# A change to a kernel

A Trainium2 kernel in raw Bass. Each change is traced through the code before it is run; then its result is given, and at the end why.

## The inputs

From the reference program:

~~~python
kernel_name = 'mk_xattn_seq_d1_seqx_r2_d6ad87'
~~~

The reference program's inputs, by name, type and shape:

~~~text
x: float32 [4, 2048, 640]
ctx_2048: float32 [4, 77, 1024]
fside_S_0: float32 [2048]
L0_xattn_W_q: float32 [640, 640]
L0_xattn_W_k: float32 [1024, 640]
L0_xattn_W_v: float32 [1024, 640]
L0_xattn_W_k_ip: float32 [1024, 640]
L0_xattn_W_v_ip: float32 [1024, 640]
L0_xattn_W_out: float32 [640, 640]
L0_xattn_b_out: float32 [640]
~~~

## The kernel

This version passes the check below. Parts that the changes do not touch are left out, as marked.

~~~python
from contextlib import ExitStack
import concourse.bass as bass
from concourse import mybir
F32 = mybir.dt.float32
F32R = mybir.dt.float32r
F16 = mybir.dt.float16
I32 = mybir.dt.int32
ALU = mybir.AluOpType
ACT = mybir.ActivationFunctionType
AX = mybir.AxisListType
RMAX = bass.bass_isa.ReduceOp.max
HEADS = 20
N_IP = 4
SEM_SCALE = 0.5
EPS = 1e-12
HG = 4
SUB = 4
TILE = 512
# ... lines 19 to 23 left out
def xattn_kernel(nc, x, ctx_in, mask, W_q, W_k, W_v, W_kip, W_vip, W_out, b_out, out):
    B, S, C = x.shape
    T_ALL, E = ctx_in.shape[1:]
    T = T_ALL - N_IP
    DH = C // HEADS
    P = 128
    CC = C // P
    EC = E // P
    NI = S // TILE
    SLOTS = NI * CC
    GK = HG * T_ALL
    XW = T + N_IP + 1 + DH
    COL_G, COL_ONE, COL_V = T, T + N_IP, T + N_IP + 1
    SPLIT = P - T
    IPR = HEADS * N_IP
    HALF = C // 2
    SCALE = float(DH) ** -0.5
    kt_d = nc.dram_tensor("kt_d", (B, CC, 2, P, T_ALL), F32, kind="Internal").ap()
    x_d = nc.dram_tensor("x_d", (B, 2, P, HEADS, XW), F16, kind="Internal").ap()
    vw_d = nc.dram_tensor("vw_d", (B, IPR + 1, 2, C), F32, kind="Internal").ap()
    top = ExitStack()
    with top:
        def tensors(stack):
            def sb(name, shape, dt):
                return stack.enter_context(nc.sbuf_tensor(name, shape, dt))
            return sb
        sb = tensors(top)
        def psum(name, dt=F32, cols=512):
            return top.enter_context(nc.psum_tensor(name, [P, cols], dt))
        def sem(name):
            return top.enter_context(nc.semaphore(name))
        ps_S = [psum("ps_S0"), psum("ps_S1")]
        ps_U = [psum("ps_U0"), psum("ps_U1")]
        ps_Q = psum("ps_Q")
        ps_M = psum("ps_M")
        ps_O = psum("ps_O")
        ps_PT = psum("ps_PT", F16, 1024)
        ident = sb("ident", [P, P], F32)
        ident16 = sb("ident16", [P, P], F16)
        wq = [sb("wq_hi", [P, CC, C], F32R), sb("wq_lo", [P, CC, C], F32R)]
        wo = [sb("wo_hi", [P, CC, C], F32R), sb("wo_lo", [P, CC, C], F32R)]
# ... lines 65 to 70 stand in the diff
    P, B, S, C, E, T, T_ALL, CC, EC = (g[k] for k in "P B S C E T T_ALL CC EC".split())
    XW, COL_G, COL_ONE, COL_V, IPR, HALF, DH, SPLIT = (
        g[k] for k in "XW COL_G COL_ONE COL_V IPR HALF DH SPLIT".split())
# ... lines 74 to 80 stand in the diff
    with stack:
        def sb(name, shape, dt):
            return stack.enter_context(nc.sbuf_tensor(name, shape, dt))
        def sem(name):
            return stack.enter_context(nc.semaphore(name))
        w_k = sb("w_k", [P, EC, C], F32)
        w_v = sb("w_v", [P, EC, C], F32)
        w_ip = sb("w_ip", [P, EC, C], F32)
        w_raw = sb("w_raw", [P, CC, C], F32)
# ... lines 90 to 126 stand in the diff
        with nc.Block() as block:
            @block.sync
            def _(sp):
                sp.dma_start(ctx_sb[:], ctx_in.rearrange("b t e -> t b e")).then_inc(ld_ctx, 16)
                sp.dma_start(w_k[:], g["W_k"].rearrange("(c p) n -> p c n", p=P)).then_inc(ld_wk, 16)
                sp.dma_start(w_ip[:], g["W_kip"].rearrange("(c p) n -> p c n", p=P)).then_inc(ld_wkip, 16)
                sp.dma_start(w_raw[:], g["W_q"].rearrange("(c p) n -> p c n", p=P)).then_inc(ld_wq, 16)
                sp.dma_start(w_v[:], g["W_v"].rearrange("(c p) n -> p c n", p=P)).then_inc(ld_wv, 16)
                sp.dma_start(mask_sb[:], g["mask"].rearrange("(k p) -> p k", p=P),
# ... lines 136 to 142 stand in the diff
                sp.wait_ge(k_hi, 2 * CC)
                sp.wait_ge(k_lo, 2 * CC)
# ... lines 145 to 169 stand in the diff
                nc.gpsimd.memset(ident[:], 0.0).then_inc(zeroed, 1)
                nc.gpsimd.memset(ident16[:], 0.0).then_inc(zeroed, 1)
                pool.wait_ge(zeroed, 2)
                for one in (ident, ident16):
                    nc.gpsimd.affine_select(out=one[:], in_=one[:], compare_op=ALU.not_equal, fill=1.0, base=0,
                                            pattern=[[-1, P]], channel_multiplier=1).then_inc(made_ident, 1)
                nc.gpsimd.memset(vip_bd[:], 0.0).then_inc(bd_zero, 1)
                for k in range(2):
                    pool.wait_ge(local_max, k + 1)
                    nc.gpsimd.partition_all_reduce(amax[:, 2 + k:3 + k], amax[:, k:k + 1], P, RMAX).then_inc(all_max, 1)
            @block.scalar
            def _(act):
                for b in range(B):
                    act.dma_start(ipn[b * N_IP:(b + 1) * N_IP, :], ctx_in[b, T:T_ALL, :]).then_inc(ld_ip, 16)
                for c in range(0, EC, 2):
                    act.wait_ge(tr_ready, c + 1)
                    nc.scalar.activation(ctxT[:, c].rearrange("p b t -> p (b t)"),
                                         ps_S[0][:, 0:B * T_ALL], ACT.Copy).then_inc(tr_even, 1)
                act.wait_ge(ld_ip, 16 * B)
                nc.scalar.activation(squares, ipn[:], ACT.Square, accum_out=ss[0:N16, 0:1]).then_inc(sq_ready, 1)
                for c in range(CC):
                    act.wait_ge(k_ready, c + 1)
                    psk = ps_U[c % 2]
                    nc.scalar.activation(kt[0][:, c, :, 0:T], psk[:, 0:B * T].rearrange("p (b t) -> p b t", b=B),
                                         ACT.Copy).then_inc(k_hi, 1)
                    nc.scalar.activation(kt[0][:, c, :, T:T_ALL],
                                         psk[:, B * T:B * T_ALL].rearrange("p (b n) -> p b n", b=B),
                                         ACT.Copy).then_inc(k_hi, 1)
# ... lines 198 to 236 stand in the diff
                def link(ins):
                    chain[0] += 1
                    ins.then_inc(dve, 1)
                    v.wait_ge(dve, chain[0])
                nc.vector.memset(kg16[:, :, 1, :], 0.0).then_inc(dve, 1)
                nc.vector.memset(kg16[:, :, 0, T_ALL:T_ALL + 1], 1.0).then_inc(dve, 1)
                chain[0] += 2
                link(nc.vector.memset(amax[:], 0.0))
                for c in range(1, EC, 2):
# ... lines 246 to 251 stand in the diff
                link(nc.vector.tensor_scalar(y.bitcast(I32), sq.bitcast(I32), -0.5, RSQRT_MAGIC, ALU.mult, ALU.add))
                for _ in range(4):
                    link(nc.vector.tensor_tensor(t, y, y, ALU.mult))
                    link(nc.vector.scalar_tensor_tensor(out=t, in0=t, scalar=-0.5, in1=sq, op0=ALU.mult, op1=ALU.mult))
                    link(nc.vector.scalar_tensor_tensor(out=y, in0=t, scalar=1.5, in1=y, op0=ALU.add, op1=ALU.mult))
                link(nc.vector.tensor_scalar(y, y, 1.0 / EPS, None, ALU.min))
                nc.vector.tensor_scalar(ipn[:], ipn[:], y, None, ALU.mult).then_inc(ipn_ready, 1)
                def key_lo(c):
                    v.wait_ge(k_hi, 2 * c + 2)
                    for s0, s1, t0, t1 in ((0, B * T, 0, T), (B * T, B * T_ALL, T, T_ALL)):
                        nc.vector.tensor_tensor(kt[1][:, c, :, t0:t1],
                                                ps_U[c % 2][:, s0:s1].rearrange("p (b t) -> p b t", b=B),
                                                kt[0][:, c, :, t0:t1].bitcast(F32), ALU.subtract).then_inc(k_lo, 1)
                key_lo(0)
                link(nc.vector.tensor_reduce(amax[0:T_ALL, 4:5], ctx_sb[:].rearrange("t b e -> t (b e)"), AX.X, ALU.max,
                                             apply_absolute_value=True))
                nc.vector.tensor_copy(amax[0:T_ALL, 0:1], amax[0:T_ALL, 4:5]).then_inc(local_max, 1)
                key_lo(1)
                v.wait_ge(wq_hi, 1)
                nc.vector.tensor_tensor(wq[1][:], w_raw[:], wq[0][:].bitcast(F32), ALU.subtract).then_inc(wq_lo, 1)
# ... lines 272 to 278 stand in the diff
                                             ALU.bitwise_and))
                link(nc.vector.reciprocal(ss[:, 6:7], ss[:, 4:5]))
# ... lines 281 to 288 stand in the diff
                v.wait_ge(kg_read, B)
                columns = ((0, T, ss[0:T, 8:9]), (T, T_ALL, ss[0:T, 9:10]))
                for c0, c1, sc in columns:
                    nc.vector.tensor_scalar(kg16[:, :, 0, c0:c1], kg_raw[:, :, c0:c1], sc, None,
                                            ALU.mult).then_inc(kg16_hi, 1)
                v.wait_ge(kg16_hi, 2)
                for c0, c1, sc in columns:
                    last = nc.vector.scalar_tensor_tensor(out=kg16[:, :, 1, c0:c1], in0=kg_raw[:, :, c0:c1],
                                                          scalar=sc, in1=kg16[:, :, 0, c0:c1],
# ... lines 298 to 326 stand in the diff
                link(nc.vector.tensor_scalar(ss[:, 5:6], amax[:, 3:4], 1e-30, None, ALU.max))
                link(nc.vector.tensor_scalar(ss[:, 5:6].bitcast(I32), ss[:, 5:6].bitcast(I32), 0x7F800000, None,
                                             ALU.bitwise_and))
                link(nc.vector.reciprocal(ss[:, 7:8], ss[:, 5:6]))
                nc.vector.tensor_scalar(ss[:, 10:11], ss[:, 7:8], float(2 ** 14), None, ALU.mult).then_inc(scaled, 1)
                link(nc.vector.tensor_scalar(inv_sv, ss[:, 5:6], float(2 ** -14), None, ALU.mult))
# ... lines 333 to 350 stand in the diff
                pe.wait_ge(ld_ctx, 16)
                for c in range(EC):
                    if c >= 2:
                        pe.wait_ge(tr_even if c % 2 == 0 else tr_odd, c // 2)
                    for b in range(B):
                        last = nc.tensor.transpose(ps_S[c % 2][:, b * T_ALL:(b + 1) * T_ALL],
                                                   ctx_sb[:, b, c * P:(c + 1) * P], ident[0:T_ALL, 0:T_ALL])
# ... lines 358 to 396 stand in the diff
                    if m >= 2:
                        pe.wait_ge(vt_read, m - 1)
                    for c in range(EC):
                        last = nc.tensor.matmul(ps_vt[m % 2][:, 0:B * T].rearrange("p (b t) -> p b t", b=B),
# ... lines 401 to 425 stand in the diff
    def has(self, n):
        return not (self.first and n < 0) and not (self.last and n >= 0)
    def count(self, per_batch, n):
        return self.b * per_batch + n
def main_loop(nc, top, g):
    P, B, S, C, T, T_ALL, CC = (g[k] for k in "P B S C T T_ALL CC".split())
    XW, COL_G, COL_ONE, COL_V, IPR, HALF, DH, SPLIT = (
        g[k] for k in "XW COL_G COL_ONE COL_V IPR HALF DH SPLIT".split())
    NI, SLOTS, GK, SCALE = (g[k] for k in "NI SLOTS GK SCALE".split())
    ps_S, ps_U, ps_Q, ps_M, ps_O, ps_PT = (g[k] for k in "ps_S ps_U ps_Q ps_M ps_O ps_PT".split())
    ident, ident16, wq, wo, mask_sb, inv_sv, inv_eps = (
        g[k] for k in "ident ident16 wq wo mask_sb inv_sv inv_eps".split())
    kt_d, x_d, vw_d, x, out = (g[k] for k in "kt_d x_d vw_d x out".split())
# ... lines 439 to 441 left out
    X_RING = NI
    assert NI == 4 and SLOTS % 4 == 0 and SLOTS % AT_RING == 0
    LT, LU = 2, 3
    PASSES = ((0, 0), (0, 1), (1, 0))
    STACK = (P, 2 * T - SPLIT)
    LO_B, HI, LO_A = 0, T - SPLIT, 2 * T - SPLIT
    Q_MMS = [(c, a, m) for c in range(CC) for a, m in PASSES]
    O_MMS = [(k, a, m) for k in range(CC + 1) for a, m in PASSES]
    Q_PARTS = 3
    Q_PIECE, O_PIECE = len(Q_MMS) // Q_PARTS, len(O_MMS) // 2
    def sb(name, shape, dt):
        return top.enter_context(nc.sbuf_tensor(name, shape, dt))
    def sem(name):
        return top.enter_context(nc.semaphore(name))
# ... lines 456 to 462 stand in the diff
    bias = [sb(f"bias{i}", [P, HG], F32) for i in range(2)]
    s_ip = [sb(f"s_ip{i}", [P, SUB * HG, N_IP], F32) for i in range(SIP_RING)]
    pr = [sb(f"pr{i}", [P, HG, T], F32) for i in range(P_RING)]
    ph = [sb(f"ph{i}", [P, HG, 2 * T], F16) for i in range(2)]
    pts = [sb(f"pts{i}", [P, HG, 2, P], F16) for i in range(2)]
    n2 = [sb(f"n2_{i}", [P, SUB * HG], F32) for i in range(2)]
    nd = [sb(f"nd{i}", [P, SUB * HG, N_IP + 1], F32) for i in range(2)]
    rd = [sb(f"rd{i}", [P, SUB * HG], F32) for i in range(2)]
    attn = [sb(f"attn{i}", [P, SUB, HG, DH], F32) for i in range(2)]
    aT = [[sb(f"aT{r}_{k}", [P, TILE], F32R) for k in range(2)] for r in range(AT_RING)]
    pip = sb("pip", [P, SUB, IPR + 1], F32)
    pipT = [sb(f"pipT{k}", [IPR + 1, TILE], F32R) for k in range(2)]
    NH = SUB * HG
    n2h, y, yt, rde, w_sem, fmx, se, three_halves = (
# ... lines 477 to 483 stand in the diff
    vw_loaded, cleared = sem("vw_loaded"), sem("cleared")
    xT_ready, xT_hi, xT_lo = sem("xT_ready"), sem("xT_hi_done"), sem("xT_lo_done")
    q_ready, q_hi, q_lo = sem("q_ready"), sem("q_hi_done"), sem("q_lo_done")
    s_ready, max_done, s_read, bias_ready = sem("s_ready"), sem("max_done"), sem("s_read"), sem("bias_ready")
    p_ready, ph_ready, pl_ready = sem("p_ready"), sem("ph_ready"), sem("pl_ready")
    pt_ready, pts_ready = sem("pt_ready"), sem("pts_ready")
    u_ready, nd_done, prod_done, rd_done, n2_done, attn_ready = (
        sem(n) for n in "u_ready nd_done prod_done rd_done n2_done attn_ready".split())
    aT_ready, aT_hi, aT_lo = sem("aT_ready"), sem("aT_hi_done"), sem("aT_lo_done")
    n2h_done, y0_ready, newton_step, y_ready = (sem(n) for n in "n2h_done y0_ready newton_step y_ready".split())
    rde_done, f_step, f_ready, ef_ready, se_done, rs_ready, mask_done, pip_ready = (
        sem(n) for n in "rde_done f_step f_ready ef_ready se_done rs_ready mask_done pip_ready".split())
    pT_ready, pT_hi, pT_lo = sem("pT_ready"), sem("pT_hi_done"), sem("pT_lo_done")
    o_ready, o_added = sem("o_ready"), sem("o_added")
# ... lines 498 to 501 left out
    OUT_AT = {(6, 3): (0, 0), (7, 0): (0, 1), (7, 1): (1, 0), (7, 2): (1, 1), (8, 0): (2, 0), (8, 1): (2, 1),
              (8, 2): (3, 0), (8, 3): (3, 1), (9, 0): (4, 0), (9, 2): (4, 1), (9, 3): (5, 0), (10, 0): (5, 1),
              (10, 2): (6, 0), (10, 3): (6, 1), (11, 0): (7, 0), (11, 1): (7, 1)}
    STORE_AT = {(7, 3): 0, (9, 0): 1, (10, 1): 2, (11, 2): 3}
    XT_AT = {(2, 3): (0, "M"), (3, 0): (1, "M"), (3, 1): (2, "Q"), (3, 2): (3, "M"), (3, 3): (4, "Q")}
    FIRST, LAST, TAIL = -4, SLOTS - 4, 7
# ... lines 508 to 515 stand in the diff
                todo.append(("q", slot + ahead, 0, part, "Q"))
        for back in range(3):
            if w.has(i - back) and (k + CC * back, s) in OUT_AT:
# ... lines 519 to 527 stand in the diff
    def before(slot, s):
        return (slot, s - 1) if s else (slot - 1, SUB - 1)
# ... lines 530 to 536 stand in the diff
                "out": (o_added, w.count(NI * OUTS, OUTS * i + c + 1))}[kind]
    def user_before(w, slot, s, entry):
        at = extras(w, slot, s)
        at = at[:at.index(entry)]
        for _ in range(UNITS):
# ... lines 542 to 547 left out
    def steps(w):
        for slot in range(FIRST, TAIL if w.last else LAST):
            for s in range(SUB):
                yield SUB * slot + s, slot, s
    with nc.Block() as block:
        @block.sync
        def _(sp):
            def turn(w):
                def rows(dram, i):
# ... lines 557 to 563 stand in the diff
                    if s == 0 and FIRST <= slot < FIRST + CC and not w.last:
                        kg = slot - FIRST
                        if w.first and kg == 0:
                            sp.wait_ge(cleared, 3)
                        if w.has(SUB * slot - 1):
                            sp.wait_ge(s_ready, w.count(UNITS, SUB * slot))
# ... lines 570 to 574 left out
                    if s == 0 and FIRST < slot <= FIRST + CC and not w.last:
                        kg = slot - FIRST - 1
                        if w.has(SUB * (slot - 1) - 1):
                            sp.wait_ge(u_ready, w.count(UNITS, SUB * (slot - 1)))
                        for tile, rows_used in enumerate(STACK):
                            sp.dma_start(xm[0:rows_used, tile, kg * HG:(kg + 1) * HG, :],
                                         x_d[bass.ds(w.b, 1)].rearrange("a k p h w -> (a k) p h w")
                                         [tile, 0:rows_used, kg * HG:(kg + 1) * HG, :]).then_inc(xm_loaded[kg], 16)
                    if s == 2 and slot == 6 and not w.last:
                        if w.has(-1):
                            sp.wait_ge(o_ready, w.count(NI * OUTS, 0))
                        sp.dma_start(vw[:].bitcast(F32),
                                     vw_d[bass.ds(w.b, 1)].rearrange("a r k c -> (a r) k c")).then_inc(vw_loaded, 16)
                    for back in (1, 2):
                        if w.has(i - back) and (k + CC * back, s) in STORE_AT:
                            j, q = i - back, STORE_AT[k + CC * back, s]
                            sp.wait_ge(o_added, w.count(NI * OUTS, OUTS * j + 2 * q + 2))
                            sp.dma_start(rows(out, j)[:, q], x_in[j % X_RING][:, q, :]).then_inc(x_stored[j % X_RING], 16)
# ... lines 593 to 596 left out
            for r in range(X_RING):
                sp.wait_ge(x_stored[r], 16 * SUB * B)
        @block.scalar
        def _(act):
            def turn(w):
                for t, slot, s in steps(w):
                    u = t - 1
                    if w.has(u):
# ... lines 605 to 608 left out
                        nc.scalar.activation(ph[u % 2][:, :, HI:LO_A], pr[u % P_RING][:], ACT.Copy).then_inc(ph_ready, 1)
                    for kind, i, c, _, m in finished(w, slot, s):
                        if kind == "x":
                            act.wait_ge(xT_ready, w.count(SLOTS, CC * i + c + 1))
                            if w.has(i - 1):
                                part = Q_MMS.index((c, *PASSES[-1])) // Q_PIECE
                                act.wait_ge(q_ready, w.count(Q_PARTS * SLOTS, Q_PARTS * (CC * i - 1) + part + 1))
                            nc.scalar.activation(xT[0][:, c, :], bank[m][:], ACT.Copy).then_inc(xT_hi, 1)
                        elif kind == "q":
                            act.wait_ge(q_ready, w.count(Q_PARTS * SLOTS, Q_PARTS * (i + 1)))
                            if w.has(i - 2):
                                act.wait_ge(s_ready, w.count(UNITS, SUB * (i - 1)))
                            nc.scalar.activation(qT[i % 2][0][:], ps_Q[:], ACT.Copy).then_inc(q_hi, 1)
                        elif kind == "attn":
# ... lines 623 to 625 left out
                            nc.scalar.activation(aT[i % AT_RING][0][:], ps_M[:], ACT.Copy, scale=inv_sv).then_inc(aT_hi, 1)
                        elif kind == "ip":
# ... lines 628 to 630 left out
                            nc.scalar.activation(pipT[0][:], ps_M[0:IPR + 1, :], ACT.Copy).then_inc(pT_hi, 1)
# ... lines 632 to 638 left out
                    if w.has(u):
# ... lines 640 to 642 left out
                        nc.scalar.activation(pts[u % 2][:].rearrange("t h k p -> t (h k p)"), ps_PT[:],
                                             ACT.Copy).then_inc(pts_ready, 1)
# ... lines 645 to 658 left out
        def _(pool):
# ... lines 660 to 664 left out
            LINKS = 4 * NEWTON - 1
            def turn(w):
                for t, slot, s in steps(w):
                    u = t - 1
                    if w.has(u):
# ... lines 670 to 672 left out
                        for col, t0, t1 in ((LO_A, 0, SPLIT), (LO_B, SPLIT, T)):
                            nc.gpsimd.tensor_tensor(ph[u % 2][:, :, col:col + t1 - t0], pr[u % P_RING][:, :, t0:t1],
                                                    ph[u % 2][:, :, HI + t0:HI + t1], ALU.subtract).then_inc(pl_ready, 1)
                    n = slot - 1
                    if s == 3 and w.has(n):
                        pool.wait_ge(y0_ready, w.count(SLOTS, n + 1))
                        link = LINKS * n
                        for it in range(NEWTON):
                            nc.gpsimd.tensor_tensor(yt[:], y[:], y[:], ALU.mult).then_inc(newton_step, 1)
                            pool.wait_ge(newton_step, w.count(LINKS * SLOTS, link + 1))
                            nc.gpsimd.tensor_tensor(yt[:], yt[:], n2h[:], ALU.mult).then_inc(newton_step, 1)
                            pool.wait_ge(newton_step, w.count(LINKS * SLOTS, link + 2))
                            nc.gpsimd.tensor_tensor(yt[:], three_halves[:], yt[:], ALU.subtract).then_inc(newton_step, 1)
                            pool.wait_ge(newton_step, w.count(LINKS * SLOTS, link + 3))
                            step = nc.gpsimd.tensor_tensor(y[:], y[:], yt[:], ALU.mult)
                            if it < NEWTON - 1:
                                step.then_inc(newton_step, 1)
                                pool.wait_ge(newton_step, w.count(LINKS * SLOTS, link + 4))
# ... lines 691 to 715 left out
        def _(v):
            def lo_part(dst, src, hi, hi_done, n, signal):
                v.wait_ge(hi_done, n)
                nc.vector.tensor_tensor(dst, src, hi.bitcast(F32), ALU.subtract).then_inc(signal, 1)
            def turn(w):
                def f_link(n, k):
                    v.wait_ge(f_step, w.count(4 * SLOTS, 4 * n + k))
                for t, slot, s in steps(w):
                    for kind, i, c, _, m in finished(w, slot, s):
                        if kind == "out":
                            v.wait_ge(o_ready, w.count(NI * OUTS, OUTS * i + c + 1))
                            half = x_in[i % X_RING][:, c // 2, (c % 2) * HALF:(c % 2 + 1) * HALF]
                            nc.vector.tensor_tensor(half, bank[m][:, 0:HALF], half, ALU.add).then_inc(o_added, 1)
# ... lines 729 to 826 left out
        def _(pe):
            def turn(w):
                for t, slot, s in steps(w):
# ... lines 830 to 868 left out
                    for entry in extras(w, slot, s):
                        kind, i, c, part, m = entry
# ... lines 871 to 903 left out
                        elif kind == "out":
                            q, h = divmod(c, 2)
                            cols = slice(h * HALF, (h + 1) * HALF)
# ... lines 907 to 927 left out
def kernel(**inputs):
# ... lines 929 to 934 left out
    for name in _INS:
        a = _np.ascontiguousarray(inputs[name])
        arrays[f"in_{name}_dram"] = a
        args.append(nc.dram_tensor(f"in_{name}_dram", a.shape, _mybir.dt.from_np(a.dtype), kind="ExternalInput").ap())
    args.append(nc.dram_tensor("out_0_dram", inputs["x"].shape, _mybir.dt.float32, kind="ExternalOutput").ap())
# ... lines 940 to 942 left out
~~~

## The check

Each version is built for the chip and then run in the instruction-level simulator with its race detector on. The run must end, and the outputs must be finite and agree with the reference within bounds. A version can fail by a data race, a semaphore race, a deadlock, NaN or inf, wrong values, a read of memory that it has not written, or a refusal by the build. The simulator fills memory that was never written with NaN and refuses most reads of bytes that still belong to an earlier tile. The race detector takes semaphore waits and drains, with what follows from them, as order. Queue order serves between TensorE's matmuls and transposes, except in the row-tile case below; on another engine it does not order a compute instruction's write after an earlier compute instruction's read, whatever the distance. It also counts as data races, when nothing orders them, two engines on one PSUM bank and 32-partition quadrant, reads included; two matmuls from different row tiles of one tiling mode into one bank and quadrant; and two Pool instructions in which different Q7 cores both read or both write the same 16 partitions, the cores being counted from each operand's start partition. A wait on an engine's compute instruction covers its earlier compute instructions. Most reads of SBUF or PSUM bytes last written under another tensor's name are refused, padding included.

## Change 1, to the kernel above

~~~diff
--- before.py
+++ after.py
@@ -65,6 +65,8 @@
         mask_sb = sb("mask_sb", [P, S // P], F32)
         inv = sb("inv", [P, 2], F32)
         inv_sv, inv_eps = inv[:, 0:1], inv[:, 1:2]
+        x_in0 = sb("x_in0", [P, SUB, C], F32)
+        x_loaded0 = sem("x_loaded0")
         prologue(nc, top, locals())
         main_loop(nc, top, locals())
 def prologue(nc, top, g):
@@ -74,7 +76,7 @@
     ps_S, ps_U, ps_Q, ps_M, ps_O = (g[k] for k in "ps_S ps_U ps_Q ps_M ps_O".split())
     ident, ident16, wq, wo, mask_sb, inv_sv, inv_eps = (
         g[k] for k in "ident ident16 wq wo mask_sb inv_sv inv_eps".split())
-    kt_d, x_d, vw_d, ctx_in = g["kt_d"], g["x_d"], g["vw_d"], g["ctx_in"]
+    kt_d, x_d, vw_d, ctx_in, x_in0, x_loaded0 = (g[k] for k in "kt_d x_d vw_d ctx_in x_in0 x_loaded0".split())
     GI = HG * N_IP
     N16 = B * N_IP
     stack = ExitStack()
@@ -90,37 +92,39 @@
         ctx_sb = sb("ctx_sb", [T_ALL, B, E], F32)
         ctxT = sb("ctxT", [P, EC, B, T_ALL], F32)
         ipn = sb("ipn", [N16, E], F32)
-        ipnT = sb("ipnT", [P, EC, N16], F32)
+        ipT = sb("ipT", [P, EC, B, N_IP], F32)
+        vip_sb = sb("vip_sb", [N16, C], F32)
         ss = sb("ss", [P, 16], F32)
         amax = sb("amax", [P, 16], F32)
-        kt = [sb("kt_hi", [P, CC, B, T_ALL], F32R), sb("kt_lo", [P, CC, B, T_ALL], F32R)]
+        kt_hi = x_in0[:].rearrange("p s c -> p (s c)")[:, 0:CC * B * T_ALL]
+        kt_hi = kt_hi.rearrange("p (c b t) -> p c b t", c=CC, b=B).bitcast(F32R)
+        kt = [kt_hi, sb("kt_lo", [P, CC, B, T_ALL], F32R)]
         vT = sb("vT", [P, CC, B * T], F32)
         kg_raw = sb("kg_raw", [T, B, T_ALL], F32)
         kg16 = sb("kg16", [T, B, 2, T_ALL + 1], F16)
         vip_bd = sb("vip_bd", [P, CC, B, HG, N_IP], F32)
-        xb = [sb(f"xb{i}", [T, 2, HEADS, XW], F16) for i in range(2)]
-        w_ip16 = w_ip[:].rearrange("p c n -> p (c n)").bitcast(F16)
-        n_xb = 2 * HEADS * XW
-        xb += [w_ip16[0:T, i * n_xb:(i + 1) * n_xb].rearrange("t (k h w) -> t k h w", k=2, w=XW) for i in range(2)]
+        xb = [sb("xb", [T, B // 2, 2, HEADS, XW], F16)]
+        w_k16 = w_k[0:T].rearrange("p c n -> p (c n)").bitcast(F16)[:, 0:B * HEADS * XW]
+        xb.append(w_k16.rearrange("t (b k h w) -> t b k h w", b=B // 2, k=2, w=XW))
         vw = [ctx_sb[0:B * GI].rearrange("t b e -> t (b e)")[:, 0:CC * C].rearrange("t (c n) -> t c n", c=CC).bitcast(F32R),
-              w_k[0:B * GI, 0:CC, :].bitcast(F32R)]
-        b_raw = w_k[0:1, CC, :]
-        b_sp = [w_k[0:1, CC + 1 + k, :].bitcast(F32R) for k in range(2)]
+              w_v[0:B * GI, 0:CC, :].bitcast(F32R)]
+        b_raw = w_v[0:1, CC, :]
+        b_sp = [w_v[0:1, CC + 1 + k, :].bitcast(F32R) for k in range(2)]
         squares = vT[0:N16].rearrange("p c n -> p (c n)")[:, 0:E]
         ld_ctx, ld_ip, ld_wk, ld_wkip, ld_wv, ld_wvip, ld_wq, ld_wo, ld_b, ld_mask = (
             sem(n) for n in "ld_ctx ld_ip ld_wk ld_wkip ld_wv ld_wvip ld_wq ld_wo ld_b ld_mask".split())
-        zeroed, made_ident, bd_zero, tr_ready, tr_even, tr_odd, ipn_ready, ipt_ready, ipt_read = (
-            sem(n) for n in "zeroed made_ident bd_zero tr_ready tr_even tr_odd ipn_ready ipt_ready ipt_read".split())
+        zeroed, made_ident, bd_zero, ip_ready, tr_ready, tr_even, tr_odd, ipn_ready, ipt_ready, ipt_read = (
+            sem(n) for n in "zeroed made_ident bd_zero ip_ready tr_ready tr_even tr_odd ipn_ready ipt_ready ipt_read".split())
         k_ready, k_hi, k_lo, kg_ready, kg_read, kg16_hi, kg16_ready = (
             sem(n) for n in "k_ready k_hi k_lo kg_ready kg_read kg16_hi kg16_ready".split())
         vt_ready, vt_read, vt_max, v_ready, xg_hi, xv_hi, x_lo = (
             sem(n) for n in "vt_ready vt_read vt_max v_ready xg_hi xv_hi x_lo".split())
-        vip_ready, vip_read, vw_ready, vw_hi, vw_lo = (
-            sem(n) for n in "vip_ready vip_read vw_ready vw_hi vw_lo".split())
+        vip_ready, vip_copied, vipt_ready, vip_read, vw_ready, vw_hi, vw_lo = (
+            sem(n) for n in "vip_ready vip_copied vipt_ready vip_read vw_ready vw_hi vw_lo".split())
         wq_hi, wq_lo, wo_hi, wo_lo, b_hi, b_lo = (sem(n) for n in "pwq_hi pwq_lo pwo_hi pwo_lo pb_hi pb_lo".split())
-        dve, local_max, all_max, scaled, stored, sq_ready = (
-            sem(n) for n in "dve local_max all_max scaled stored sq_ready".split())
-        ps_vw = [ps_O, ps_M]
+        dve, local_max, all_max, scaled, kt_stored, stored, sq_ready = (
+            sem(n) for n in "dve local_max all_max scaled kt_stored stored sq_ready".split())
+        ps_vw = [ps_U[0], ps_U[1]]
         ps_vt = [ps_U[0], ps_U[1]]
         ps_v = [ps_S[0], ps_S[1], ps_O, ps_M]
         VC = (CC - 1) * P
@@ -136,7 +140,6 @@
                              allow_slow_non_contiguous=True).then_inc(ld_mask, 16)
                 sp.wait_ge(k_ready, CC)
                 sp.dma_start(w_ip[:], g["W_vip"].rearrange("(c p) n -> p c n", p=P)).then_inc(ld_wvip, 16)
-                sp.dma_start(b_raw, g["b_out"].rearrange("(a n) -> a n", a=1)).then_inc(ld_b, 16)
                 sp.wait_ge(wq_hi, 1)
                 sp.wait_ge(wq_lo, 1)
                 sp.dma_start(w_raw[:], g["W_out"].rearrange("(c p) n -> p c n", p=P)).then_inc(ld_wo, 16)
@@ -145,25 +148,31 @@
                 for part in range(2):
                     for b in range(B):
                         sp.dma_start(kt_d[b, :, part].rearrange("c p t -> p c t"),
-                                     kt[part][:, :, b, :].bitcast(F32)).then_inc(stored, 16)
+                                     kt[part][:, :, b, :].bitcast(F32)).then_inc(kt_stored, 16)
+                sp.wait_ge(kt_stored, 16 * 2 * B)
+                sp.dma_start(x_in0[:], g["x"][0, 0:TILE].rearrange("(s p) c -> p s c", p=P)).then_inc(x_loaded0, 16)
+                sp.wait_ge(vt_ready, CC)
+                sp.dma_start(b_raw, g["b_out"].rearrange("(a n) -> a n", a=1)).then_inc(ld_b, 16)
+                for pair in range(B // 2):
+                    for tile, row, part, lo_t, hi_t in ((0, 0, 0, 0, T), (0, T, 0, 0, SPLIT),
+                                                        (1, 0, 0, SPLIT, T), (1, T - SPLIT, 1, 0, T)):
+                        if part == 0:
+                            sp.wait_ge(xv_hi, B + 2 * pair + 2)
+                        else:
+                            sp.wait_ge(x_lo, B + 2 * pair + 2)
+                        sp.dma_start(x_d[2 * pair:2 * pair + 2, tile, row:row + hi_t - lo_t].rearrange("b t h w -> t b h w"),
+                                     xb[pair][lo_t:hi_t, :, part]).then_inc(stored, 16)
                 sp.wait_ge(b_hi, 1)
                 sp.wait_ge(b_lo, 1)
                 for part in range(2):
                     for b in range(B):
                         sp.dma_start(vw_d[b, IPR:IPR + 1, part], b_sp[part].bitcast(F32)).then_inc(stored, 16)
-                sp.wait_ge(vw_hi, 2 * CC)
-                sp.wait_ge(vw_lo, 2 * CC)
-                for part in range(2):
+                for part, done in ((0, vw_hi), (1, vw_lo)):
+                    sp.wait_ge(done, 2 * CC)
                     for b in range(B):
                         sp.dma_start(vw_d[b, 0:IPR, part].rearrange("(c r) n -> r c n", r=GI),
                                      vw[part][b * GI:(b + 1) * GI].bitcast(F32)).then_inc(stored, 16)
-                for b in range(B):
-                    sp.wait_ge(x_lo, B + b + 1)
-                    for tile, row, part, lo_t, hi_t in ((0, 0, 0, 0, T), (0, T, 0, 0, SPLIT),
-                                                        (1, 0, 0, SPLIT, T), (1, T - SPLIT, 1, 0, T)):
-                        sp.dma_start(x_d[b, tile, row:row + hi_t - lo_t],
-                                     xb[b][lo_t:hi_t, part]).then_inc(stored, 16)
-                sp.wait_ge(stored, 16 * (2 * B + 2 * B + 2 * B + 4 * B))
+                sp.wait_ge(stored, 16 * (2 * B + 2 * B + 2 * B))
                 sp.wait_ge(ld_mask, 16)
             @block.gpsimd
             def _(pool):
@@ -198,39 +207,33 @@
                     if c == 1:
                         act.wait_ge(ld_wq, 16)
                         nc.scalar.activation(wq[0][:], w_raw[:], ACT.Copy).then_inc(wq_hi, 1)
-                act.wait_ge(ld_b, 16)
-                nc.scalar.activation(b_sp[0], b_raw, ACT.Copy).then_inc(b_hi, 1)
                 act.wait_ge(ld_wo, 16)
                 nc.scalar.activation(wo[0][:], w_raw[:], ACT.Copy).then_inc(wo_hi, 1)
-                def gram_hi(b):
-                    act.wait_ge(kg16_ready, 1)
-                    nc.scalar.activation(xb[b][:, 0, :, 0:COL_V],
+                act.wait_ge(kg16_ready, 1)
+                for b in range(B):
+                    nc.scalar.activation(xb[b // 2][:, b % 2, 0, :, 0:COL_V],
                                          kg16[:, b, 0, :].unsqueeze(1).to_broadcast([T, HEADS, COL_V]),
                                          ACT.Copy).then_inc(xg_hi, 1)
-                gram_hi(0)
-                gram_hi(1)
-                act.wait_ge(vip_ready, 1)
-                gram_hi(2)
-                gram_hi(3)
                 for m in range(CC):
                     act.wait_ge(vt_ready, m + 1)
                     nc.scalar.activation(vT[:, m, :], ps_vt[m % 2][:, 0:B * T], ACT.Copy).then_inc(vt_read, 1)
-                    if m == 0:
-                        for n in range(2 * CC):
-                            c, h = divmod(n, 2)
-                            act.wait_ge(vw_ready, n + 1)
-                            nc.scalar.activation(vw[0][:, c, h * HALF:(h + 1) * HALF], ps_vw[n % 2][0:B * GI, 0:HALF],
-                                                 ACT.Copy).then_inc(vw_hi, 1)
                 act.wait_ge(scaled, 1)
                 act.wait_ge(v_ready, B)
                 for b in range(B):
-                    nc.scalar.activation(xb[b][:, 0, (CC - 1) * HG:HEADS, COL_V:XW],
+                    nc.scalar.activation(xb[b // 2][:, b % 2, 0, (CC - 1) * HG:HEADS, COL_V:XW],
                                          ps_Q[0:T, b * P:(b + 1) * P].rearrange("t (h d) -> t h d", d=DH),
                                          ACT.Copy, scale=ss[0:T, 10:11]).then_inc(xv_hi, 1)
                 for b in range(B):
-                    nc.scalar.activation(xb[b][:, 0, 0:(CC - 1) * HG, COL_V:XW],
+                    nc.scalar.activation(xb[b // 2][:, b % 2, 0, 0:(CC - 1) * HG, COL_V:XW],
                                          ps_v[b][0:T, 0:VC].rearrange("t (h d) -> t h d", d=DH),
                                          ACT.Copy, scale=ss[0:T, 10:11]).then_inc(xv_hi, 1)
+                act.wait_ge(ld_b, 16)
+                nc.scalar.activation(b_sp[0], b_raw, ACT.Copy).then_inc(b_hi, 1)
+                for n in range(2 * CC):
+                    c, h = divmod(n, 2)
+                    act.wait_ge(vw_ready, n + 1)
+                    nc.scalar.activation(vw[0][:, c, h * HALF:(h + 1) * HALF], ps_vw[n % 2][0:B * GI, 0:HALF],
+                                         ACT.Copy).then_inc(vw_hi, 1)
             @block.vector
             def _(v):
                 chain = [0]
@@ -246,6 +249,9 @@
                     v.wait_ge(tr_ready, c + 1)
                     nc.vector.tensor_copy(ctxT[:, c].rearrange("p b t -> p (b t)"),
                                           ps_S[1][:, 0:B * T_ALL]).then_inc(tr_odd, 1)
+                v.wait_ge(tr_even, EC // 2)
+                v.wait_ge(tr_odd, EC // 2)
+                nc.vector.tensor_copy(ipT[:], ctxT[:, :, :, T:T_ALL]).then_inc(ip_ready, 1)
                 v.wait_ge(sq_ready, 1)
                 sq, y, t = ss[0:N16, 1:2], ss[0:N16, 2:3], ss[0:N16, 3:4]
                 link(nc.vector.tensor_scalar(sq, ss[0:N16, 0:1], TINY, None, ALU.max))
@@ -272,7 +278,9 @@
                 for c in range(2, CC):
                     key_lo(c)
                 v.wait_ge(ipt_ready, 1)
-                nc.vector.tensor_copy(ipnT[:], ps_M[:, 0:EC * N16].rearrange("p (c n) -> p c n", c=EC)).then_inc(ipt_read, 1)
+                v.wait_ge(ip_ready, 1)
+                nc.vector.tensor_copy(ctxT[:, :, :, T:T_ALL],
+                                      ps_M[:, 0:EC * N16].rearrange("p (c b n) -> p c b n", c=EC, b=B)).then_inc(ipt_read, 1)
                 v.wait_ge(all_max, 1)
                 link(nc.vector.tensor_scalar(ss[:, 4:5], amax[:, 2:3], 1e-30, None, ALU.max))
                 link(nc.vector.tensor_scalar(ss[:, 4:5].bitcast(I32), ss[:, 4:5].bitcast(I32), 0x7F800000, None,
@@ -281,8 +289,6 @@
                 link(nc.vector.tensor_scalar(ss[:, 8:9], ss[:, 6:7], ss[:, 6:7], K_SCALE, ALU.mult, ALU.mult))
                 link(nc.vector.tensor_scalar(ss[:, 9:10], ss[:, 6:7], G_SCALE, None, ALU.mult))
                 link(nc.vector.tensor_scalar(inv_eps, ss[:, 4:5], 1.0 / (EPS * G_SCALE), None, ALU.mult))
-                v.wait_ge(b_hi, 1)
-                nc.vector.tensor_tensor(b_sp[1], b_raw, b_sp[0].bitcast(F32), ALU.subtract).then_inc(b_lo, 1)
                 for b in range(B):
                     v.wait_ge(kg_ready, b + 1)
                     nc.vector.tensor_copy(kg_raw[:, b, :], ps_S[b % 2][0:T, 0:T_ALL]).then_inc(kg_read, 1)
@@ -298,29 +304,15 @@
                                                           op0=ALU.mult, op1=ALU.subtract)
                     link(last)
                 nc.vector.memset(ss[:, 15:16], 0.0).then_inc(kg16_ready, 1)
-                v.wait_ge(vip_ready, 1)
-                v.wait_ge(bd_zero, 1)
-                for j in range(HG):
-                    r = slice(j * DH, (j + 1) * DH)
-                    nc.vector.tensor_copy(vip_bd[r, :, :, j, :],
-                                          ps_M[r, 0:CC * N16].rearrange("p (c b n) -> p c b n", c=CC, b=B)
-                                          ).then_inc(vip_read, 1)
                 for b in range(B):
-                    link(nc.vector.tensor_copy(xb[b][:, 1, :, 0:COL_V],
+                    link(nc.vector.tensor_copy(xb[b // 2][:, b % 2, 1, :, 0:COL_V],
                                                kg16[:, b, 1, :].unsqueeze(1).to_broadcast([T, HEADS, COL_V])))
+                v.wait_ge(wo_hi, 1)
+                nc.vector.tensor_tensor(wo[1][:], w_raw[:], wo[0][:].bitcast(F32), ALU.subtract).then_inc(wo_lo, 1)
                 for m in range(CC):
                     v.wait_ge(vt_read, m + 1)
                     nc.vector.tensor_reduce(amax[:, 8 + m:9 + m], vT[:, m, :], AX.X, ALU.max,
                                             apply_absolute_value=True).then_inc(vt_max, 1)
-                    if m == 0:
-                        for n in range(2 * CC):
-                            c, h = divmod(n, 2)
-                            cols = slice(h * HALF, (h + 1) * HALF)
-                            v.wait_ge(vw_hi, n + 1)
-                            nc.vector.tensor_tensor(vw[1][:, c, cols], ps_vw[n % 2][0:B * GI, 0:HALF],
-                                                    vw[0][:, c, cols].bitcast(F32), ALU.subtract).then_inc(vw_lo, 1)
-                        v.wait_ge(wo_hi, 1)
-                        nc.vector.tensor_tensor(wo[1][:], w_raw[:], wo[0][:].bitcast(F32), ALU.subtract).then_inc(wo_lo, 1)
                 v.wait_ge(vt_max, CC)
                 nc.vector.tensor_reduce(amax[:, 1:2], amax[:, 8:8 + CC], AX.X, ALU.max).then_inc(local_max, 1)
                 v.wait_ge(all_max, 2)
@@ -333,18 +325,36 @@
                 v.wait_ge(scaled, 1)
                 v.wait_ge(xv_hi, B)
                 for b in range(B):
-                    nc.vector.scalar_tensor_tensor(out=xb[b][:, 1, (CC - 1) * HG:HEADS, COL_V:XW],
+                    nc.vector.scalar_tensor_tensor(out=xb[b // 2][:, b % 2, 1, (CC - 1) * HG:HEADS, COL_V:XW],
                                                    in0=ps_Q[0:T, b * P:(b + 1) * P].rearrange("t (h d) -> t h d", d=DH),
                                                    scalar=ss[0:T, 10:11],
-                                                   in1=xb[b][:, 0, (CC - 1) * HG:HEADS, COL_V:XW],
+                                                   in1=xb[b // 2][:, b % 2, 0, (CC - 1) * HG:HEADS, COL_V:XW],
                                                    op0=ALU.mult, op1=ALU.subtract).then_inc(x_lo, 1)
                 for b in range(B):
                     v.wait_ge(xv_hi, B + b + 1)
-                    nc.vector.scalar_tensor_tensor(out=xb[b][:, 1, 0:(CC - 1) * HG, COL_V:XW],
+                    nc.vector.scalar_tensor_tensor(out=xb[b // 2][:, b % 2, 1, 0:(CC - 1) * HG, COL_V:XW],
                                                    in0=ps_v[b][0:T, 0:VC].rearrange("t (h d) -> t h d", d=DH),
                                                    scalar=ss[0:T, 10:11],
-                                                   in1=xb[b][:, 0, 0:(CC - 1) * HG, COL_V:XW],
+                                                   in1=xb[b // 2][:, b % 2, 0, 0:(CC - 1) * HG, COL_V:XW],
                                                    op0=ALU.mult, op1=ALU.subtract).then_inc(x_lo, 1)
+                v.wait_ge(b_hi, 1)
+                nc.vector.tensor_tensor(b_sp[1], b_raw, b_sp[0].bitcast(F32), ALU.subtract).then_inc(b_lo, 1)
+                for h in range(2):
+                    v.wait_ge(vip_ready, h + 1)
+                    nc.vector.tensor_copy(vip_sb[:, h * HALF:(h + 1) * HALF], ps_U[h][0:N16, 0:HALF]).then_inc(vip_copied, 1)
+                v.wait_ge(vipt_ready, 1)
+                v.wait_ge(bd_zero, 1)
+                for j in range(HG):
+                    r = slice(j * DH, (j + 1) * DH)
+                    nc.vector.tensor_copy(vip_bd[r, :, :, j, :],
+                                          ps_S[0][r, 0:CC * N16].rearrange("p (c b n) -> p c b n", c=CC, b=B)
+                                          ).then_inc(vip_read, 1)
+                for n in range(2 * CC):
+                    c, h = divmod(n, 2)
+                    cols = slice(h * HALF, (h + 1) * HALF)
+                    v.wait_ge(vw_hi, n + 1)
+                    nc.vector.tensor_tensor(vw[1][:, c, cols], ps_vw[n % 2][0:B * GI, 0:HALF],
+                                            vw[0][:, c, cols].bitcast(F32), ALU.subtract).then_inc(vw_lo, 1)
             @block.tensor
             def _(pe):
                 pe.wait_ge(made_ident, 2)
@@ -358,39 +368,31 @@
                     last.then_inc(tr_ready, 1)
                 pe.wait_ge(tr_even, EC // 2)
                 pe.wait_ge(tr_odd, EC // 2)
+                pe.wait_ge(ip_ready, 1)
                 for m in range(CC):
                     if m >= 2:
                         pe.wait_ge(k_lo, 2 * (m - 1))
-                    for lo_c, hi_c, t0, t1, w, ld in ((0, B * T, 0, T, w_k, ld_wk), (B * T, B * T_ALL, T, T_ALL, w_ip, ld_wkip)):
+                    for lo_c, hi_c, rows, w, ld in ((0, B * T, ctxT[:, :, :, 0:T], w_k, ld_wk),
+                                                    (B * T, B * T_ALL, ipT[:], w_ip, ld_wkip)):
                         pe.wait_ge(ld, 16)
                         for c in range(EC):
                             last = nc.tensor.matmul(
                                 ps_U[m % 2][:, lo_c:hi_c].rearrange("p (b t) -> p b t", b=B),
-                                w[:, c, m * P:(m + 1) * P], ctxT[:, c, :, t0:t1], start=c == 0, stop=c == EC - 1)
+                                w[:, c, m * P:(m + 1) * P], rows[:, c], start=c == 0, stop=c == EC - 1)
                     last.then_inc(k_ready, 1)
                 pe.wait_ge(ipn_ready, 1)
                 for c in range(EC):
                     last = nc.tensor.transpose(ps_M[:, c * N16:(c + 1) * N16], ipn[:, c * P:(c + 1) * P],
                                                ident[0:N16, 0:N16])
                 last.then_inc(ipt_ready, 1)
+                pe.wait_ge(ipt_read, 1)
                 for b in range(B):
                     if b >= 2:
                         pe.wait_ge(kg_read, b - 1)
                     for c in range(EC):
-                        nc.tensor.matmul(ps_S[b % 2][0:T, 0:T], ctxT[:, c, b, 0:T], ctxT[:, c, b, 0:T],
-                                         start=c == 0, stop=c == EC - 1)
-                    pe.wait_ge(ipt_read, 1)
-                    for c in range(EC):
-                        last = nc.tensor.matmul(ps_S[b % 2][0:T, T:T_ALL], ctxT[:, c, b, 0:T],
-                                                ipnT[:, c, b * N_IP:(b + 1) * N_IP], start=c == 0, stop=c == EC - 1)
+                        last = nc.tensor.matmul(ps_S[b % 2][0:T, 0:T_ALL], ctxT[:, c, b, 0:T], ctxT[:, c, b, :],
+                                                start=c == 0, stop=c == EC - 1)
                     last.then_inc(kg_ready, 1)
-                pe.wait_ge(ld_wvip, 16)
-                for m in range(CC):
-                    for c in range(EC):
-                        last = nc.tensor.matmul(
-                            ps_M[:, m * N16:(m + 1) * N16].rearrange("p (b t) -> p b t", b=B),
-                            w_ip[:, c, m * P:(m + 1) * P], ctxT[:, c, :, T:T_ALL], start=c == 0, stop=c == EC - 1)
-                last.then_inc(vip_ready, 1)
                 pe.wait_ge(ld_wv, 16)
                 pe.wait_ge(k_lo, 2 * CC)
                 for m in range(CC):
@@ -401,25 +403,35 @@
                                                 w_v[:, c, m * P:(m + 1) * P], ctxT[:, c, :, 0:T],
                                                 start=c == 0, stop=c == EC - 1)
                     last.then_inc(vt_ready, 1)
-                    if m == 0:
-                        pe.wait_ge(vip_read, HG)
-                        pe.wait_ge(ld_wo, 16)
-                        for n in range(2 * CC):
-                            c, h = divmod(n, 2)
-                            if n >= 2:
-                                pe.wait_ge(vw_lo, n - 1)
-                            last = nc.tensor.matmul(ps_vw[n % 2][0:B * GI, 0:HALF],
-                                                    vip_bd[:, c].rearrange("p b j n -> p (b j n)"),
-                                                    w_raw[:, c, h * HALF:(h + 1) * HALF], start=True, stop=True)
-                            last.then_inc(vw_ready, 1)
                 pe.wait_ge(kg_read, B)
-                pe.wait_ge(vw_lo, 2 * CC)
                 pe.wait_ge(vt_read, CC)
                 for b in range(B):
                     for m in range(CC):
                         dst = ps_v[b][0:T, m * P:(m + 1) * P] if m < CC - 1 else ps_Q[0:T, b * P:(b + 1) * P]
                         last = nc.tensor.transpose(dst, vT[:, m, b * T:(b + 1) * T], ident[:])
                     last.then_inc(v_ready, 1)
+                pe.wait_ge(ld_wvip, 16)
+                for h in range(2):
+                    for c in range(EC):
+                        last = nc.tensor.matmul(ps_U[h][0:N16, 0:HALF], ipT[:, c].rearrange("p b n -> p (b n)"),
+                                                w_ip[:, c, h * HALF:(h + 1) * HALF], start=c == 0, stop=c == EC - 1)
+                    last.then_inc(vip_ready, 1)
+                pe.wait_ge(vip_copied, 2)
+                pe.wait_ge(x_lo, B + 1)
+                for c in range(CC):
+                    last = nc.tensor.transpose(ps_S[0][:, c * N16:(c + 1) * N16], vip_sb[:, c * P:(c + 1) * P],
+                                               ident[0:N16, 0:N16])
+                last.then_inc(vipt_ready, 1)
+                pe.wait_ge(vip_read, HG)
+                pe.wait_ge(ld_wo, 16)
+                for n in range(2 * CC):
+                    c, h = divmod(n, 2)
+                    if n >= 2:
+                        pe.wait_ge(vw_lo, n - 1)
+                    last = nc.tensor.matmul(ps_vw[n % 2][0:B * GI, 0:HALF],
+                                            vip_bd[:, c].rearrange("p b j n -> p (b j n)"),
+                                            w_raw[:, c, h * HALF:(h + 1) * HALF], start=True, stop=True)
+                    last.then_inc(vw_ready, 1)
 class Window:
     def __init__(self, b, first=False, last=False):
         self.b, self.first, self.last = b, first, last
@@ -456,7 +468,7 @@
     kbd = sb("kbd", [P, 2, CC, GK], F32R)
     xm = sb("xm", [P, 2, HEADS, XW], F16)
     vw = sb("vw_sb", [IPR + 1, 2, C], F32R)
-    x_in = [sb(f"x_in{i}", [P, SUB, C], F32) for i in range(X_RING)]
+    x_in = [g["x_in0"]] + [sb(f"x_in{i}", [P, SUB, C], F32) for i in range(1, X_RING)]
     xT = [sb("xT_hi", [P, CC, TILE], F32R), sb("xT_lo", [P, CC, TILE], F32R)]
     qT = [[sb(f"qT{r}_{k}", [P, TILE], F32R) for k in range(2)] for r in range(2)]
     smax = [sb(f"smax{i}", [P, HG], F32) for i in range(2)]
@@ -477,7 +489,7 @@
         sb(n, [P, NH], F32) for n in "n2h y yt rde w_sem fmx se three_halves".split())
     f = sb("f", [P, NH, N_IP], F32)
     ef = sb("ef", [P, NH, N_IP], F32)
-    x_loaded = [sem(f"x_loaded{i}") for i in range(X_RING)]
+    x_loaded = [g["x_loaded0"]] + [sem(f"x_loaded{i}") for i in range(1, X_RING)]
     x_stored = [sem(f"x_stored{i}") for i in range(X_RING)]
     kbd_loaded = [sem(f"kbd_loaded{k}") for k in range(CC)]
     xm_loaded = [sem(f"xm_loaded{k}") for k in range(CC)]
@@ -508,8 +520,6 @@
     def extras(w, slot, s):
         todo = []
         i, k = divmod(slot, CC)
-        if s == 1 and w.has(slot - 2):
-            todo.append(("attn", slot - 2, 0, 0, "M"))
         if (k, s) in Q_AT:
             ahead, part = Q_AT[k, s]
             if w.has(slot + ahead):
@@ -519,9 +529,11 @@
                 half, part = OUT_AT[k + CC * back, s]
                 entry = ("out", i - back, half, part, "Q" if w.last and i - back == -1 and half % 2 else "O")
                 todo.insert(len(todo) - 1 if todo and todo[-1][0] == "q" and todo[-1][3] < 2 else len(todo), entry)
+        if s == 1 and w.has(slot - 2):
+            todo.append(("attn", slot - 2, 0, 0, "M"))
         if (k, s) in XT_AT and w.has(i + 1):
             c, m = XT_AT[k, s]
-            todo.append(("x", i + 1, c, 0, m))
+            todo.append(("x", i + 1, c, 0, "MOQMO"[c] if w.first and i + 1 == 0 else m))
         if k == 1 and s == 2 and w.has(i - 1):
             todo.append(("ip", i - 1, 0, 0, "M"))
         return todo
@@ -530,7 +542,7 @@
     def finished(w, slot, s):
         last_part = {"q": Q_PARTS - 1, "out": 1}
         done = [e for e in extras(w, *before(slot, s)) if e[3] == last_part.get(e[0], 0)]
-        return sorted(done, key=lambda e: e[0] != "q")
+        return sorted(done, key=lambda e: ("out", "q").index(e[0]) if e[0] in ("out", "q") else 2)
     def emptied(w, kind, i, c):
         return {"x": (xT_lo, w.count(SLOTS, CC * i + c + 1)), "q": (q_lo, w.count(SLOTS, i + 1)),
                 "attn": (aT_lo, w.count(SLOTS, i + 1)), "ip": (pT_lo, w.count(NI, i + 1)),
@@ -557,7 +569,7 @@
                     return dram[bass.ds(w.b + i // NI, 1)].rearrange("a (i s p) c -> (a i) p s c", s=SUB, p=P)[i % NI]
                 for t, slot, s in steps(w):
                     i, k = divmod(slot, CC)
-                    if s == 0 and k == 1 and w.has(i + 1):
+                    if s == 0 and k == 1 and w.has(i + 1) and not (w.first and i + 1 == 0):
                         if w.has(i + 1 - X_RING):
                             sp.wait_ge(x_stored[(i + 1) % X_RING], w.count(16 * SUB, 0))
                         sp.dma_start(x_in[(i + 1) % X_RING][:], rows(x, i + 1)).then_inc(x_loaded[(i + 1) % X_RING], 16)
~~~

### Trace

1. The diff, hunk by hunk.
- Top: `x_in0` [P,SUB,C] F32 and `x_loaded0` now exist before the prologue.
- Prologue buffers: `ipnT` becomes `ipT`, `vip_sb` is new, `kt_hi` is a view of `x_in0`, `xb` is one paired tensor plus a view of `w_k`, `vw[1]` and the bias rows move to `w_v`, and `ps_vw` moves from `ps_O`/`ps_M` to `ps_U`. New semaphores: `ip_ready`, `vip_copied`, `vipt_ready`, `kt_stored`.
- SP: bias load later, early x load, paired `x_d` stores, count now 6B.
- ACT: `vw` and bias work moves to the end.
- DVE: `ipT` copy, normalised rows into `ctxT`, vip copies, reordering.
- PE: joined gram matmuls, vip matmul plus transpose, `vw` last.
- Main loop: `x_in[0]` and `x_loaded[0]` reused, `attn` placed after `out`/`q`, x banks "MOQMO" in the first window, `finished` sorted out, q, rest, and the first load skipped.

2. Sizes. `ps_v` has four entries, so B=4. `CC=5`, `C=640`, `DH=32` fit `HEADS=20` and `HG=4`. `w_v[0:1, CC+1+k]` reaches index 7, so EC is at least 8; taking EC=8, T=73, T_ALL=77, XW=110. `w_k16` needs 4·20·110=8800 F16 of 10240. Split by b=2,k=2,h=20,w=110 it is again 8800. `kt_hi` needs 5·4·77=1540 of 2560 floats. Both fit.

3. Space per partition. Top: 512+256+25600+25600+64+8+10240=62280. Prologue: weights 74240, `ctx_sb` 16384, `ctxT` 9856, `ipn` 4096, `ipT` 512, `vip_sb` 2560, `ss`/`amax` 128, `kt_lo` 6160, `vT` 5840, `kg_raw` 1232, `kg16` 1248, `vip_bd` 1280, `xb` 17600: 141136. The total is 203416, against 212992 by the Trainium skill's SBUF page (224 KiB less 16 KiB scratch). It fits by about 9 KiB. In the main loop `x_in0` merely changes place.

4. Could the x load overwrite `kt_hi` too early? Its readers are `key_lo` on DVE and the stores. SP has `sp.wait_ge(k_lo, 2 * CC)`, 10 increments, then `sp.wait_ge(kt_stored, 16 * 2 * B)`, all 8 stores and nothing else on that semaphore. The Trainium skill's DMA page says a full count means landed data. ACT writes are covered by `k_hi`. The name is `x_in0` throughout.

5. `ipT` and `ctxT`. DVE copies after `tr_even` 4 and `tr_odd` 4, both reachable with EC=8. PE waits `ip_ready` before K, which reads `ctxT[..., 0:T]` and `ipT[:]`. Overwriting columns T:T_ALL with normalised rows follows `ipt_ready`, which PE raises after all K matmuls, and DVE also waits `ip_ready` for its own read. Does any later reader want raw columns? Gram wants normalised ones; vip now reads `ipT`; V reads 0:T. Gram waits `ipt_read`. Values agree, and one start/stop group of 77 columns replaces two.

6. `xb[1]` over `w_k`. ACT writes after `kg16_ready`, which follows `kg_ready`, hence all K matmuls. DVE's lo writes come after the same `kg_ready` waits. The old tenants of `w_k` are gone. W_vip goes into `w_ip` after `k_ready` 5, and no `xb` lives there now.

7. Bias in `w_v`. `b_raw` is loaded after `sp.wait_ge(vt_ready, CC)`, so every V matmul has ended. ACT waits `ld_b`, DVE waits `b_hi`, SP waits `b_hi` and `b_lo`. `vw[1]` uses chunks 0..4 and bias 5..7, so they are disjoint. `vw[0]` over `ctx_sb` is written after `vw_ready`, whose PE chain waits on `vip_read`, later on DVE than the `ctx_sb` reduction.

8. `x_d` stores. `xv_hi` runs 1..4 for the last head group, then 5..8 for b=0..3. Pair 0 waits 6, pair 1 waits 8; `x_lo` likewise. Earlier gram writes of ACT and DVE are covered by those waits. Rows: tile 0 gets 73+55=128, tile 1 gets 18+73=91, as in `STACK`. Slice `[lo_t:hi_t, :, part]` is t,b,h,w and the DRAM side is rearranged to the same order. All 110 columns and 20 heads are written first. The total is 8+8+8=24 stores = 6B, matching `2 * B + 2 * B + 2 * B`.

9. PSUM after the removed `pe.wait_ge(vw_lo, 2 * CC)`. The V transposes write `ps_S`, `ps_O`, `ps_M`, `ps_Q`; `vw` no longer uses O or M, `ps_M`'s reader is covered by `ipt_read`, and `ps_S` by `kg_read` 4. The vip matmuls into `ps_U[h]` follow `vt_read` 5. DVE reads `ps_U[h]` after `vip_ready` h+1. `vw` n=0 follows `vip_read` 4, later on DVE than the copies. For n=2 PE waits `vw_lo` 1, for n=9 it waits 8: the same bank's last reader each time.

10. Does the vip transpose hit `ps_S[0]` while `ps_v[0]` is still read? `pe.wait_ge(x_lo, B + 1)` is the DVE read for b=0, itself after `xv_hi` 5, the ACT read. Later b use other banks, so the bank is quiet. `vip_sb` is complete at `vip_copied` 2. Chunk c lands in columns 16c..16c+15 in (b n) order, as the old matmul gave. The four DVE copies start at partitions 0,32,64,96 and match source to destination.

11. Deadlock in the prologue? ACT waits `ld_wo` before gram; SP issues that after `wq_lo`, which DVE does after `key_lo(1)`. SP then waits K, `kt_stored`, `vt_ready`; PE reaches V with no SP step beyond `ld_wv`, issued at the start. `ld_b` precedes SP's wait on `xv_hi`, and ACT needs it only after `xv_hi` 8. DVE waits `b_hi` before the vip copies, and ACT can supply it. No cycle appears.

12. First x load. The prologue gives `x_loaded0` one increment of 16 and the guard `not (w.first and i + 1 == 0)` removes exactly one. The source `(s p)` of `x[0, 0:TILE]` equals `rows(x, 0)`. The PE wait is in left-out lines; the count is unchanged.

13. Banks in the first window. x chunks use M,O,Q,M,O at slots -3 to -2. For chunk 4 the previous O user is chunk 1; for the first `out` at slot 6 it is chunk 4, about 35 units back, with `emptied` giving `xT_lo` 5. The lookup's body is partly left out, but it reads the same `extras`. Could a later window find a different bank than was used? Its look-back gives i+1 of -1 or less where the first window had 3 or less; only i+1==0 of the first is special, and nearer O users (outs) intervene. This holds.

14. `out` before `attn` in a step. `out` part 1 at (7,0) needs the `attn` of slot 4, made at (6,1), and `ip` at (6,2): both earlier steps. No `out` needs its own step's `attn`. x and `ip` keep their place after `attn` in M. `finished` handles `out` first, with `o_ready` from the previous PE step. Left-out `attn` waits on consumed `aT` would only be met sooner.

15. Weighing. No printed line breaks ordering, space or values. The riskiest access is the x load over `kt_hi` left in flight past the prologue, closed by `sp.wait_ge(kt_stored, 16 * 2 * B)` on one side and by the unchanged `x_loaded[0]` count on the other. Next is the vip transpose into `ps_S[0]`, closed by `x_lo` B+1. The forecast is a pass, with residual doubt in the left-out bank lookup.

Verdict before the run: it passes the check (chance of passing: 86 in 100).

### Result

The version passed the check.

## Why change 1 passed

A near version failed with a data race:

~~~text
RaceCondition: Single-core race (core 0)
WRITE(kbd) without proper synchronization with prior op WRITE(kbd) which is Pool instruction #14, but this WRITE is only synchronized with Pool instructions through #13. The current op is SDMA packets on HWDGE queue of SP (qSPDynamicHW) engines 0,1,2,3,4,5,6,7,8,9,10,11,12,13,14,15 (#42 on engine 0).
Prior Instruction I-4126 :  PL Memset out=[dt.float32@kbd_set:[[3080, 128], [1, 3080]]] mode=Const constant=0  update:S[cleared]++1
[cut]
~~~

From that version to this one:

~~~diff
--- before.py
+++ after.py
@@ -570,7 +570,5 @@
                 for t, slot, s in steps(w):
                     i, k = divmod(slot, CC)
-                    if s == 0 and k == 1 and w.has(i + 1):
-                        if w.first and i + 1 == 0:
-                            continue
+                    if s == 0 and k == 1 and w.has(i + 1) and not (w.first and i + 1 == 0):
                         if w.has(i + 1 - X_RING):
                             sp.wait_ge(x_stored[(i + 1) % X_RING], w.count(16 * SUB, 0))
~~~

The easiest place to break was the skipped first x load. The changed guard is `if s == 0 and k == 1 and w.has(i + 1) and not (w.first and i + 1 == 0):`. The load that it removes belongs to slot -4, since divmod(-4, 5) gives i = -1, k = 1. That slot is also `FIRST`. In the same step stands `if s == 0 and FIRST <= slot < FIRST + CC and not w.last:`, where kg = 0 executes `sp.wait_ge(cleared, 3)`. The passing form skips only the x load, so that wait still runs.

The near version used `continue`, which left the whole SP step. It dropped the only printed `cleared` wait on SP, along with the kg = 0 work. The message fits this: an SP DMA writes `kbd` while ordered only through Pool #13, and Pool #14 is the memset that increments `cleared`. The DMA is likely the kg = 1 load at slot -3, the next group once kg = 0 is skipped; the message names no group. Any shortage from the missing kg = 0 load is not run.

The deciding rule is that a DMA overwriting memset bytes must be ordered after that memset, here by SP's wait on `cleared`. The message applies it, and the Trainium skill's architecture page says that engines synchronise only through semaphores.

The x data is safe too: `sp.wait_ge(kt_stored, 16 * 2 * B)` covers the 8 stores before `x_in0` is overwritten.

On a chip. No chip run of this version is shown, and a pass in the simulator leaves that open.

The trace in hindsight. The forecast was right. Step 4 (`kt_stored` against the x load) and step 12 (one increment supplied, one removed) carry it. Step 12 did not look at what else shares slot -4 on SP, namely `sp.wait_ge(cleared, 3)`, which is the near version's failure. Step 13 says "about 35 units back"; chunk 4 is at slot -2, s 3 and the first `out` at slot 6, s 3, so the distance is 32 units. The byte sum in step 3 recounts to 203416. Steps 12, 13 and 14 lean partly on left-out lines: the PE wait on `x_loaded`, the bank lookup and the `aT` waits. The pass settles those doubts for the simulator.

To carry over. When one action in an unrolled loop step is skipped for the first window, list the other blocks guarded by the same slot and s, and check that their waits, here `cleared`, still execute before the first DMA write.
